# A change to a kernel

A Trainium2 kernel in raw Bass. Each change is traced through the code before it is run; then its result is given, and at the end why.

## The inputs

From the reference program:

~~~python
kernel_name = 'mk_adaln_d1_jaxref_r8_616be5'
~~~

The reference program's inputs, by name, type and shape:

~~~text
L0_attn_x: float32 [8, 512, 128]
L0_attn_Wq: float32 [128, 128]
L0_attn_Wk: float32 [128, 128]
L0_attn_Wv: float32 [128, 128]
L0_attn_Wo: float32 [128, 128]
L0_ffn_Wqkv: float32 [6, 128, 3072]
L0_ffn_q_scale: float32 [6, 64]
L0_ffn_k_scale: float32 [6, 64]
L0_ffn_Wo: float32 [6, 1024, 128]
L0_ffn_ln_g: float32 [6, 128]
L0_ffn_ln_b: float32 [6, 128]
L0_ffn_W1: float32 [6, 128, 682]
L0_ffn_b1: float32 [6, 682]
L0_ffn_W2: float32 [6, 341, 128]
L0_ffn_b2: float32 [6, 128]
L0_c: float32 [8, 128]
L0_wmod: float32 [128, 768]
~~~

## The kernel

This version passes the check below. Parts that the changes do not touch are left out, as marked.

~~~python
import concourse.bass as bass
from concourse import mybir
from contextlib import ExitStack
import numpy as np
BATCH, TOKENS, DIM = 8, 512, 128
P = 128
TILES = TOKENS // P
A_HEADS = 16
A_HDIM = DIM // A_HEADS
DEPTH, HEADS, HDIM, WINDOW = 6, 16, 64, 32
INNER = HEADS * HDIM
FF = int(DIM * 4 * 2 / 3)
# ... lines 13 to 16 left out
NSEQ = DEPTH * BATCH
MASKED = -1e30
FFC = [(0, 128), (128, 128), (256, FF - 256)]
VECS = 9
def constants():
# ... lines 22 to 28 left out
    out["a_rope"] = np.stack([cos.T[row] * root, sin.T[row] * root, cos.T[row], sin.T[row]], 1).astype(f)
# ... lines 30 to 54 left out
    first = bad | ((np.arange(P)[:, None] < WINDOW) & (b < WINDOW))
    m = np.concatenate([np.where(bad, MASKED, 0.0), np.where(first, MASKED, 0.0), causal, np.eye(P)], 1)
    out["masks"] = m.astype(mybir.dt.np(mybir.dt.bfloat16))
    return out
class Tally:
    def __init__(self, steady, keep=lambda e: True):
        self.steady = [e for e in steady if keep(e)]
        self.first = [e for e in self.steady if not e.endswith("'")]
        self.last = [e for e in self.steady if e.endswith("'")]
    def at(self, n, name):
        if isinstance(n, int) and n == 0:
            return self.first.index(name) + 1
# ... lines 67 to 96 stand in the diff
def bank_of(name):
    return FILLS.index(name) % 2
def program(nc, t_in, out):
    f32, f32r, bf16 = mybir.dt.float32, mybir.dt.float32r, mybir.dt.bfloat16
    ALU, ACT, AX = mybir.AluOpType, mybir.ActivationFunctionType, mybir.AxisListType
    def need(eng, sem, value):
        if not isinstance(value, int) or value > 0:
            eng.wait_ge(sem, value)
    ctx = ExitStack()
    with ctx:
# ... lines 107 to 111 left out
        resT = sb("resT", [P, BATCH, TOKENS])
# ... lines 113 to 118 left out
        vecs = sb("vecs", [P, VECS, DEPTH])
        x_attended = nc.dram_tensor("x_attended", (P, BATCH * TILES, DIM), f32, kind="Internal").ap()
        part_a(nc, t_in, alloc, need, x_attended, resT, ident, masks, causal_mask, ident_bf, mod, vecs)
        part_b(nc, t_in, alloc, need, resT, ident, win_mask, ident_bf, vecs)
        part_c(nc, out, alloc, need, x_attended, resT, ident, mod)
NEWTON = 3
RSQRT_STEPS = 1 + 3 * NEWTON
def rsqrt(nc, dve, x, y, t, sem, base):
    i32, ALU = mybir.dt.int32, mybir.AluOpType
    nc.vector.tensor_scalar(y.bitcast(i32), x.bitcast(i32), -0.5, float(0x5F3759DF), ALU.mult, ALU.add).then_inc(sem, 1)
    for i in range(NEWTON):
        dve.wait_ge(sem, base + 3 * i + 1)
        nc.vector.tensor_tensor(t, y, y, ALU.mult).then_inc(sem, 1)
        dve.wait_ge(sem, base + 3 * i + 2)
        nc.vector.scalar_tensor_tensor(t, t, -0.5, x, ALU.mult, ALU.mult).then_inc(sem, 1)
        dve.wait_ge(sem, base + 3 * i + 3)
        nc.vector.scalar_tensor_tensor(y, t, 1.5, y, ALU.add, ALU.mult).then_inc(sem, 1)
    dve.wait_ge(sem, base + RSQRT_STEPS)
def part_a(nc, t_in, alloc, need, x_attended, resT, ident, masks, causal_mask, ident_bf, mod, vecs):
# ... lines 138 to 140 left out
    with ctx:
        sb, ps, sem = alloc(ctx)
# ... lines 143 to 156 left out
        var = sb("var", [P, TILES])
# ... lines 158 to 160 left out
        cur = sb("cur", [P, 6])
# ... lines 162 to 200 left out
        def gfull(b, name):
            return b * NG + gens.index(name) + 1
# ... lines 203 to 210 left out
        def _(sp):
# ... lines 212 to 224 left out
            with nc.sync.Fori(0, BATCH) as b:
                sp.wait_ge(g_dve, (b + 1) * (NG - NA))
                tiles = bass.ds(b * TILES, TILES)
# ... lines 228 to 233 left out
        def _(pe):
# ... lines 235 to 251 left out
            with nc.tensor.Fori(0, BATCH) as b:
                def fill(name, body):
                    i = gens.index(name)
# ... lines 255 to 263 left out
                def project(w, src):
                    return lambda bank: nc.tensor.matmul(bank[:, :], w, src, start=True, stop=True)
                pe.wait_ge(nrm, b * 8 + 4)
                fill("h", transposes4(lambda j: xn[:, j, :]))
                s, v = gfree(b, gens.index("h"))
# ... lines 269 to 273 left out
                def values(bank):
                    for j in range(TILES):
                        last = nc.tensor.matmul(bank[:, j * P:(j + 1) * P], hT[:, j * P:(j + 1) * P],
                                                wT[:, 2, :], start=True, stop=True)
                    return last
# ... lines 279 to 288 left out
                def scores(i):
                    h, j = units[i]
                    g, hh = divmod(h, 4)
                    if j == 0 and hh == 0:
                        pe.wait_ge(*gfree(b, gens.index(f"g{2 * g + 1}")))
# ... lines 294 to 313 left out
                def weigh(i):
                    h, j = units[i]
                    if by_act[i]:
                        pe.wait_ge(t_act, b * act_count[-1] + act_count[i])
                    else:
                        pe.wait_ge(t_dve, b * dve_count[-1] + dve_count[i])
                    if i == 0:
                        pe.wait_ge(*gfree(b, gens.index("v")))
                    for k in range(j + 1):
                        last = nc.tensor.matmul(po[:, j * P + A_HDIM * h:j * P + A_HDIM * (h + 1)],
                                                probT[:, i % 2, k * P:(k + 1) * P],
                                                vtok[:, k, A_HDIM * h:A_HDIM * (h + 1)],
                                                start=(k == 0), stop=(k == j))
                    last.then_inc(o_full, 1)
# ... lines 328 to 344 left out
                pe.wait_ge(*gfree(b, gens.index("h2")))
        @block.scalar
        def _(act):
# ... lines 348 to 352 left out
            with nc.scalar.Fori(0, BATCH) as b:
# ... lines 354 to 373 left out
                for i, (h, j) in enumerate(units):
# ... lines 375 to 377 left out
                    nc.scalar.activation(prob[:, i % 3, 0:(j + 1) * P], sc[i % 3][:, 0:(j + 1) * P], ACT.Exp,
                                         bias=negmax[:, i:i + 1], accum_out=den[:, j, h:h + 1]).then_inc(e_d, 1)
# ... lines 380 to 383 left out
                fill("oT", oT[:, :], gen[gens.index("oT") % 2][:, :], ACT.Copy)
                fill("y", yT[:, :], gen[gens.index("y") % 2][:, :], ACT.Copy, scale=cur[:, 2:3])
                fill("h2", resT[:, bass.ds(b, 1), :], gen[gens.index("h2") % 2][:, :].rearrange("p (o t) -> p o t", o=1), ACT.Identity,
                     bias=cur[:, 3:4], scale=cur[:, 4:5])
        @block.vector
        def _(dve):
            nc.vector.memset(vecs[:, :, :], 0.0).then_inc(vec_z, 1)
            dve.wait_ge(ev_w, 1)
            for i in range(2):
                src = wT[:, i, :].rearrange("p (a two) -> p a two", two=2)
                dst = wT[:, 4 + i, :].rearrange("p (a two) -> p a two", two=2)
                nc.vector.tensor_scalar(dst[:, :, 0:1], src[:, :, 1:2], -1.0, None, ALU.mult).then_inc(rot_w, 1)
# ... lines 396 to 398 left out
            for i, (o, w) in enumerate(pieces):
                nc.vector.tensor_copy(vecs[0:w, i, :], sc[2][0:w, 8 * i:8 * i + DEPTH]).then_inc(vec_e, 1)
# ... lines 401 to 405 left out
            nc.vector.tensor_scalar(both, both, 1.0, None, ALU.add).then_inc(mod_d, 1)
            nc.vector.tensor_scalar(sgn[:, :, :], gates, 0.0, 2.0, ALU.is_ge, ALU.mult).then_inc(mod_d, 1)
            dve.wait_ge(mod_d, 2)
            nc.vector.tensor_scalar(sgn[:, :, :], sgn[:, :, :], -1.0, None, ALU.add).then_inc(mod_d, 1)
            dve.wait_ge(mod_d, 3)
            nc.vector.tensor_tensor(gates, gates, sgn[:, :, :], ALU.mult).then_inc(mod_d, 1)
            dve.wait_ge(mod_d, 4)
            nc.vector.scalar_tensor_tensor(gates, gates, 0.25, sgn[:, :, :], ALU.max, ALU.mult).then_inc(mod_d, 1)
            dve.wait_ge(mod_d, 5)
            dve.wait_ge(x_in, 16)
            with nc.vector.Fori(0, BATCH) as b:
                nc.vector.tensor_copy(cur[:, :].rearrange("p (m o) -> p m o", o=1), mod[:, :, bass.ds(b, 1)]).then_inc(cur_d, 1)
                def norm(half):
                    base = b * 18 + 9 * half
                    for j in range(TILES):
                        nc.vector.bn_stats(stats[:, j:j + 1, :], xtok[:, bass.ds(b * TILES + j, 1), :]).then_inc(st, 1)
# ... lines 422 to 426 left out
                    nc.vector.tensor_scalar(var[:, :].rearrange("p (t o) -> p t o", o=1), mv[:, :, 1:2], 1e-5, None,
                                            ALU.add).then_inc(st, 1)
                    dve.wait_ge(st, base + 9)
                    rsqrt(nc, dve, var[:, :], rstd[:, :], var_t[:, :], rstd_d, (b * 2 + half) * RSQRT_STEPS)
                    for j in range(TILES):
                        nc.vector.tensor_scalar(xn[:, j:j + 1, :], xtok[:, bass.ds(b * TILES + j, 1), :], mv[:, j, 0:1],
                                                rstd[:, j:j + 1], ALU.subtract, ALU.mult).then_inc(nrm, 1)
                norm(0)
                for c, (name, rname) in enumerate((("q", "qr"), ("k", "kr"))):
                    dve.wait_ge(g_fill, gfull(b, name))
                    nc.vector.tensor_tensor(rot1[:, c, :], gen[gens.index(name) % 2][:, :], rope[:, 2 * c, :],
                                            ALU.mult).then_inc(g_dve, 1)
                    dve.wait_ge(g_fill, gfull(b, rname))
                    nc.vector.tensor_tensor(rot2[:, c, :], gen[gens.index(rname) % 2][:, :], rope[:, 2 * c + 1, :],
                                            ALU.mult).then_inc(g_dve, 1)
                    dve.wait_ge(*gfree(b, gens.index(rname)))
                    nc.vector.tensor_tensor(rot1[:, c, :], rot1[:, c, :], rot2[:, c, :], ALU.add).then_inc(rope_a, 1)
                for c in range(2):
                    dve.wait_ge(hi_d, b * 2 + c + 1)
                    nc.vector.tensor_tensor(qk_lo[:, c, :], rot1[:, c, :], qk_hi[:, c, :].bitcast(f32),
                                            ALU.subtract).then_inc(lo_d, 1)
# ... lines 448 to 466 left out
                nc.vector.tensor_tensor(otok[:, :, :].rearrange("p t (h d) -> p t h d", h=A_HEADS),
                                        po[:, :].rearrange("p (t h d) -> p t h d", t=TILES, h=A_HEADS),
                                        rden[:, :, :].rearrange("p t (h o) -> p t h o", o=1).broadcast_to([P, TILES, A_HEADS, A_HDIM]),
                                        ALU.mult).then_inc(ot_d, 1)
                dve.wait_ge(g_fill, gfull(b, "yt"))
                xb = xtok[:, bass.ds(b * TILES, TILES), :]
                nc.vector.tensor_tensor(xb, gen[gens.index("yt") % 2][:, :].rearrange("p (t f) -> p t f", t=TILES), xb,
                                        ALU.add).then_inc(g_dve, 1)
                dve.wait_ge(*gfree(b, gens.index("yt")))
                dve.sem_inc(passed, 1)
                norm(1)
                dve.wait_ge(*gfree(b, gens.index("h2")))
def part_b(nc, t_in, alloc, need, resT, ident, win_mask, ident_bf, vecs):
# ... lines 480 to 482 left out
    with ctx:
        sb, ps, sem = alloc(ctx)
# ... lines 485 to 490 left out
        vec = sb("vec", [P, VECS])
# ... lines 492 to 501 left out
        var = sb("var_b", [P, 3, TILES])
# ... lines 503 to 516 left out
        x1 = sb("x1", [P, TOKENS])
        xs = sb("xs", [P, TOKENS])
        xc = sb("xc", [P, TOKENS])
# ... lines 520 to 523 left out
        ring = [ps(f"ring{i}", [P, 512]) for i in range(2)]
# ... lines 525 to 534 left out
        clamp_done = sem("clamp_done"); spread_done = sem("spread_done")
        rn_done = sem("rn_done"); qkn_done = sem("qkn_done"); rc_done = sem("rc_done"); rs_done = sem("rs_done")
        fill = sem("fill"); act_free = sem("act_free"); dve_free = sem("dve_free")
        scr_full = sem("scr_full"); max_done = sem("max_done"); sub_done = sem("sub_done")
        exp_done = sem("exp_done"); sum_done = sem("sum_done"); inv_done = sem("inv_done")
# ... lines 540 to 546 stand in the diff
        stage = [[(slice(0, 64), WINDOW, 0, half_tokens), (slice(64, P), WINDOW + 1, 0, half_tokens - 1)],
                 [(slice(0, 64), WINDOW + half_tokens, half_tokens, half_tokens),
                  (slice(64, P), WINDOW + half_tokens, half_tokens - 1, half_tokens)]]
        def pipelined(eng, engine, body):
            body(0, True, False)
            with engine.Fori(1, NSEQ) as n:
                body(n, True, True)
            body(NSEQ, False, True)
        def free_before(n, name):
            kind = FILL.first if isinstance(n, int) and n == 0 else \
                FILL.last if isinstance(n, int) and n == NSEQ else FILL.steady
            i = kind.index(name)
            for k in range(i - 1, -1, -1):
                if bank_of(kind[k]) == bank_of(name):
                    e = kind[k]
# ... lines 562 to 569 stand in the diff
            def load_qks(layer):
                for c, name in enumerate(("L0_ffn_q_scale", "L0_ffn_k_scale")):
                    sp.dma_start(qks[:, c, :], t_in[name][layer, :].broadcast_to([P, HDIM])).then_inc(qks_in, 16)
            load_qks(bass.ds(0, 1))
            def load_wo(layer):
                src = t_in["L0_ffn_Wo"][layer, :, :]
# ... lines 576 to 579 left out
            def load_ffn(layer):
                sp.dma_start(w1[:, :], t_in["L0_ffn_W1"][layer, :, :].rearrange("l p f -> p (l f)")).then_inc(w1_in, 16)
                w2v = t_in["L0_ffn_W2"]
                sp.dma_start(w2[:, 0:2, :], w2v[layer, 0:2 * P, :].rearrange("l (c p) f -> p (l c) f", p=P)).then_inc(w2_in, 16)
                sp.dma_start(w2[0:FF - 2 * P, 2, :], w2v[layer, 2 * P:FF, :].rearrange("l p f -> p (l f)")).then_inc(w2_in, 16)
# ... lines 585 to 587 left out
            load_wo(bass.ds(0, 1))
            load_ffn(bass.ds(0, 1))
            def body(n, cur, prev):
                for j in range(TILES):
                    if cur and j == 0:
                        sp.wait_ge(w_lo_done, BATCH + n)
                        src = wqkv[bass.ds((n // BATCH + 1) % DEPTH, 1), :, bass.ds((n % BATCH) * WCHUNK, WCHUNK)]
                        sp.dma_start(w_raw[:, :], src.rearrange("l p f -> p (l f)")).then_inc(raw_in, 16)
                        sp.wait_ge(rope_done, n * 3 + 3)
                        load_qks(bass.ds(((n + 1) // BATCH) % DEPTH, 1))
                    if cur and prev:
                        layer = bass.ds(n // BATCH, 1)
                        if j == 1:
                            sp.wait_ge(fill, FILL.at(n, "wo1'"))
                            load_wo(layer)
                        if j == 3:
                            sp.wait_ge(fill, FILL.at(n, "down'"))
                            load_ffn(layer)
                    if cur:
                        sp.wait_ge(act_free, ACT_FREE.at(n, f"V{j}1"))
                        sp.sem_inc(sp_passed, 1)
                        if j or prev:
                            sp.wait_ge(fill, FILL.at(n, f"O{(j - 1) % TILES}1" + ("" if j else "'")))
                        own, before = vown[:, j % 2, :, :, :], vown[:, 1 - j % 2, :, :, :]
                        for dst, k, rows, src, b in ((64, 0, 64, own[0:64], 1), (0, 0, 64, own[64:P], 1),
                                                     (32, 1, 96, own[0:96], 0), (0, 1, 32, before[96:P], 0),
                                                     (0, 2, 64, own[32:96], 1), (96, 2, 32, own[0:32], 1),
                                                     (64, 2, 32, before[96:P], 1)):
# ... lines 616 to 618 left out
        def _(pe):
            pe.wait_ge(zeroed, 6)
            def body(n, cur, prev):
                m = n - 1
                parity = (n // BATCH) % 2
                def begin(name):
                    need(pe, *free_before(n, name))
                    return ring[bank_of(name)]
# ... lines 627 to 630 left out
                def project(j, q, c):
                    if j == 0 and c == 0:
                        pe.wait_ge(x_lo_done, 2 + q * 4)
                        pe.wait_ge(w_lo_done, BATCH + q)
                    if j == 2 and c == 0:
                        pe.wait_ge(x_lo_done, 4 + q * 4)
                    xcols = slice(WINDOW + j * P, WINDOW + (j + 1) * P)
                    par = (q // BATCH) % 2
                    need(pe, qkn_done, q * 8 + 2 * j + c - 1)
                    for k in range(2):
                        off = c * INNER + k * 512
                        def cols(w, off=off):
                            return w[:, bass.ds(par, 1), off:off + 512]
                        last = split_product(proj[c][:, k * 512:(k + 1) * 512], xcols, cols)
                    last.then_inc(proj_full, 1)
                def values(t, b):
                    start = WINDOW + t * P
                    bank = begin(f"V{t}{b}")
                    def cols(w):
                        return w[:, bass.ds(parity, 1), 2 * INNER:3 * INNER].rearrange(
                            "p o (q h d) -> p (o q) h d", h=2, d=HDIM)[:, :, b, :]
                    split_product(bank[:, :], slice(start, start + P), cols).then_inc(fill, 1)
                def transpose_probs(t, mark):
                    pe.wait_ge(prob_done, (m if mark else n) * 4 + t + 1)
                    for i in range(2):
                        bank = begin(f"P{t}{i}{mark}")
# ... lines 657 to 659 left out
                def weigh(t, mark):
                    pe.wait_ge(act_free, ACT_FREE.at(n, f"P{t}1{mark}"))
                    pe.wait_ge(moved, ((m if mark else n) * 4 + t + 1) * 7 * 16)
                    for s in range(2):
                        bank = begin(f"O{t}{s}{mark}")[:, :].rearrange("p (q k) -> p q k", q=PAIRS)
                        pe.sem_inc(pe_passed, 1)
                        for p in range(PAIRS):
                            for w in range(4):
                                b = s ^ (w // 2)
                                k = (w % 2 == 0) * 2 + b - 1
                                v = vown[:, t % 2, 0, p, :] if k < 0 else vmoved[:, k, p, :]
                                last = nc.tensor.matmul(
                                    bank[32 * w:32 * w + 32, p, :], pT[64 * s:64 * s + 64, p, 32 * w:32 * w + 32],
                                    v[64 * s:64 * s + 64, :], start=True, stop=True)
                        last.then_inc(fill, 1)
                def turn(t, mark):
                    pe.wait_ge(act_free, ACT_FREE.at(n, f"O{t}1{mark}"))
                    for i in range(2):
                        bank = begin(f"Q{t}{i}{mark}")
                        for p in range(4):
                            last = nc.tensor.transpose(bank[:, p * P:(p + 1) * P],
                                                       otok[:, 4 * i + p, :, :].rearrange("p s d -> p (s d)"), ident[:, :])
                        last.then_inc(fill, 1)
                def feed_down():
                    pe.wait_ge(w2_in, n * 32)
                    pe.wait_ge(dve_free, DVE_FREE.at(n, "up5'"))
                    bank = begin("down'")
# ... lines 687 to 689 left out
                def transpose_qk(j, k):
                    for c in range(2):
                        if k == 0:
                            pe.wait_ge(add_done, n * 8 + 2 * j + c + 1)
                        bank = begin(f"T{j}{2 * k + c}")
                        for p in range(4):
                            o = (4 * k + p) * P
                            last = nc.tensor.transpose(bank[:, p * P:(p + 1) * P], rc[:, c, o:o + P], ident[:, :])
                        last.then_inc(fill, 1)
                def score(j, k):
                    pe.wait_ge(act_free, ACT_FREE.at(n, f"T{j}{2 * k + 1}"))
# ... lines 701 to 707 left out
                    for p in range(4 * k, 4 * k + 4):
                        for b in range(2):
                            for w in range(4):
                                s = b ^ (w // 2)
                                rows = slice(64 * b, 64 * b + 64)
# ... lines 713 to 718 left out
                if isinstance(n, int) and n == 0:
                    for c in range(2):
                        project(0, 0, c)
                def output(i):
                    pe.wait_ge(wo_in, n * 48)
                    pe.wait_ge(act_free, ACT_FREE.at(n, "Q31'"))
                    bank = begin(f"wo{i}'")
                    for p in range(PAIRS):
                        ot = oT[:, p, :].rearrange("p (t i k) -> p t i k", t=TILES, i=2)[:, :, i, :]
                        last = nc.tensor.matmul(bank[:, 0:TOKENS // 2], wo[:, i, p, :], ot, start=(p == 0),
                                                stop=(p == PAIRS - 1))
                    last.then_inc(fill, 1)
                def feed_up(first):
                    pe.wait_ge(w1_in, n * 16)
                    pe.wait_ge(h_done, m + 1)
                    for i in range(3):
                        o, w = FFC[i]
                        o += FF if first == 0 else 0
                        bank = begin(f"up{first + i}'")
                        nc.tensor.matmul(bank[0:w, :], w1[:, o:o + w], xc[:, :], start=True, stop=True).then_inc(fill, 1)
                for j in range(TILES):
# ... lines 740 to 753 stand in the diff
                        bank = begin("var'")
                        for i in range(TILES):
                            last = nc.tensor.matmul(bank[:, i:i + 1], xq[:, i * P:(i + 1) * P], mean_w[:, 0:1],
                                                    start=True, stop=True)
                        last.then_inc(fill, 1)
                    if cur:
                        score(j, 0)
                        values(j, 0)
# ... lines 762 to 773 stand in the diff
                        nc.tensor.matmul(bank[:, :], mean_w[:, :], xs[:, :], start=True, stop=True).then_inc(fill, 1)
                    if prev and j == 2:
                        pe.wait_ge(spread_done, m + 1)
                        bank = begin("spread'")
# ... lines 778 to 789 stand in the diff
            act.wait_ge(zeroed, 6)
            def stage_hi(seq, half):
                for rows, col, tok, width in stage[half]:
                    nc.scalar.activation(xa_hi[rows, col:col + width], resT[rows, seq, tok:tok + width],
                                         ACT.Copy).then_inc(x_hi_done, 1)
# ... lines 795 to 798 left out
            for s in range(BATCH):
                split_hi(slice(0, 1), slice(s * WCHUNK, (s + 1) * WCHUNK), (s + 1) * 16)
            stage_hi(slice(0, 1), 0)
            def body(n, cur, prev):
                m = n - 1
                def empty(name, dst, src=None):
                    act.wait_ge(fill, FILL.at(n, name))
                    nc.scalar.activation(dst, ring[bank_of(name)][:, :] if src is None else src, ACT.Copy).then_inc(act_free, 1)
# ... lines 807 to 810 left out
                if isinstance(n, int) and n == 0:
                    for c in range(2):
                        squares_of(0, 0, c)
                for j in range(TILES):
                    t, mark = (j - 1) % TILES, "'" if j == 0 else ""
                    on = prev if j == 0 else cur
                    ahead = (j + 1, n) if j < TILES - 1 else (0, n + 1)
                    def qk_out(k):
                        for c, dst in enumerate((qT[:, 4 * k:4 * k + 4, :],
                                                 kT[:, 4 * k:4 * k + 4, WINDOW + j * P:WINDOW + (j + 1) * P])):
                            name = f"T{j}{2 * k + c}"
                            empty(name, dst, ring[bank_of(name)][:, :].rearrange("p (q k) -> p q k", q=4))
                    def values_out(b):
                        name = f"V{j}{b}"
                        if b == 0:
                            need(act, moved, (n * 4 + j) * 7 * 16)
                        empty(name, vown[:, j % 2, b, :, :],
                              ring[bank_of(name)][:, :].rearrange("p (q d) -> p q d", q=PAIRS))
                    if prev and j == 3:
                        for i in range(3):
                            w = FFC[i][1]
                            act.wait_ge(fill, FILL.at(n, f"up{i}'"))
                            nc.scalar.activation(hid[0:w, i, :], ring[bank_of(f"up{i}'")][0:w, :], ACT.Gelu,
                                                 bias=vec[0:w, 6 + i:7 + i]).then_inc(act_free, 1)
                    if cur:
                        squares_of(*ahead, 0)
                        qk_out(0)
                        squares_of(*ahead, 1)
                    if prev and j == 1:
                        act.wait_ge(dve_free, DVE_FREE.at(n, "wo1'"))
                        nc.scalar.activation(xs[0:64, :], x1[0:64, :], ACT.Copy).then_inc(xs_done, 1)
                        nc.scalar.activation(xs[64:P, 1:TOKENS], x1[64:P, 0:TOKENS - 1], ACT.Copy).then_inc(xs_done, 1)
                    if cur:
                        qk_out(1)
                        values_out(0)
                    if on:
# ... lines 847 to 854 stand in the diff
                    if on:
                        for s in range(2):
# ... lines 857 to 862 stand in the diff
                                  ring[bank_of(name)][:, :].rearrange("p (q k) -> p q k", q=4))
                    if prev and j == 1:
                        act.wait_ge(dve_free, DVE_FREE.at(n, "mean'"))
                        nc.scalar.activation(xq, xc[:, :], ACT.Square).then_inc(xq_done, 1)
                    if prev and j == 2:
# ... lines 868 to 873 stand in the diff
                        split_hi(bass.ds((n // BATCH + 1) % 2, 1), bass.ds((n % BATCH) * WCHUNK, WCHUNK),
                                 (n + 1 + BATCH) * 16)
                    if cur and j == 2:
                        stage_hi(bass.ds((n + 1) % BATCH, 1), 0)
            pipelined(act, nc.scalar, body)
        @block.gpsimd
        def _(pool):
# ... lines 881 to 883 left out
            nc.gpsimd.memset(xs[:, 0:1], 0.0).then_inc(zeroed, 1)
            nc.gpsimd.memset(mean_w[:, :], 1.0 / DIM).then_inc(zeroed, 1)
            nc.gpsimd.memset(vown[:, 1, :, :, :], 0.0).then_inc(zeroed, 1)
            pool.wait_ge(consts_in, 16)
            def split_lo(parity, off, count):
# ... lines 889 to 896 stand in the diff
                    need(pool, rc_done, q * 8)
                    pool.wait_ge(qks_in, q * 32 + 32)
                    nc.gpsimd.tensor_tensor(rope[:, 0, :, :, :], rope0[:, 0, :, :, :],
                                            qks[:, :, :].rearrange("p (o c) d -> p o c d", o=1).broadcast_to([P, TILES, 2, HDIM]), ALU.mult).then_inc(rope_done, 1)
                    for s in range(2):
                        h, o = slice(32 * s, 32 * s + 32), slice(32 - 32 * s, 64 - 32 * s)
                        nc.gpsimd.tensor_tensor(rope[:, 1, :, :, h], rope0[:, 1, :, :, h],
                                                qks[:, :, o].rearrange("p (o c) d -> p o c d", o=1).broadcast_to([P, TILES, 2, HDIM // 2]), ALU.mult).then_inc(rope_done, 1)
                    pool.wait_ge(rope_done, q * 3 + 3)
                def turned_half(j, q):
                    for c in range(2):
# ... lines 908 to 913 left out
                        for s in range(2):
                            ins = nc.gpsimd.tensor_tensor(dst[:, :, s, :], src[:, :, 1 - s, :],
                                                          tab[:, :, s, :].broadcast_to([P, HEADS, HDIM // 2]),
                                                          ALU.mult)
                        ins.then_inc(rs_done, 1)
                if isinstance(n, int) and n == 0:
                    make_rope(0)
                    turned_half(0, 0)
                if cur:
                    for j in range(TILES):
# ... lines 924 to 926 left out
                        pool.wait_ge(inv_done, n * 4 + j + 1)
                        pr = prob[j % 2][:, :, :, :]
                        nc.gpsimd.tensor_tensor(
                            pr, pr, rinv[:, :, :].rearrange("p q (s o) -> p q s o", o=1).broadcast_to([P, PAIRS, 2, KEYS]),
# ... lines 931 to 936 stand in the diff
            dve.wait_ge(zeroed, 6)
            dve.wait_ge(consts_in, 16)
            def stage_lo(seq, half, count):
                for i, (rows, col, tok, width) in enumerate(stage[half]):
# ... lines 941 to 954 stand in the diff
                    dve.wait_ge(ss_done, q * 8 + 2 * j + 2)
                    nc.vector.tensor_scalar(ssum[:, :, :], ssum[:, :, :], 1e-24, None, ALU.max).then_inc(clamp_done, 1)
                    dve.wait_ge(clamp_done, q * 4 + j + 1)
                    rsqrt(nc, dve, ssum[:, :, :], rnorm[:, :, :], rtmp[:, :, :], rn_done, (q * 4 + j) * RSQRT_STEPS)
                def r3(ap):
                    return ap.rearrange("p (o t) -> p o t", o=1)
                def normalise(c, j, q):
                    u = q * 8 + 2 * j + c
                    need(dve, rs_done, u - 1)
                    nc.vector.tensor_tensor(
# ... lines 965 to 967 left out
                        ALU.mult).then_inc(qkn_done, 1)
                def straight_half(c, j, q):
# ... lines 970 to 972 left out
                    nc.vector.tensor_tensor(
                        rc[:, c, :].rearrange("p (h d) -> p h d", h=HEADS),
                        qkn[:, c, :].rearrange("p (h d) -> p h d", h=HEADS),
                        rope[:, 0, j, c:c + 1, :].broadcast_to([P, HEADS, HDIM]), ALU.mult).then_inc(rc_done, 1)
                def add_halves(c, j, q):
                    dve.wait_ge(rs_done, q * 8 + 2 * j + c + 1)
                    dve.wait_ge(rc_done, q * 8 + 2 * j + c + 1)
                    nc.vector.tensor_tensor(rc[:, c, :], rc[:, c, :], rs[:, c, :], ALU.add).then_inc(add_done, 1)
                def add_attention(i):
                    dve.wait_ge(fill, FILL.at(n, f"wo{i}'"))
                    def part(ap):
                        return ap.rearrange("p o (t i k) -> p (o t) i k", t=TILES, i=2)[:, :, i, :]
                    nc.vector.tensor_tensor(part(r3(x1[:, :])),
                                            ring[bank_of(f"wo{i}'")][:, 0:TOKENS // 2].rearrange("p (t k) -> p t k", t=TILES),
                                            part(resT[:, seq, :]), ALU.add).then_inc(dve_free, 1)
                if isinstance(n, int) and n == 0:
                    norms_of(0, 0)
                    for c in range(2):
                        normalise(c, 0, 0)
                        straight_half(c, 0, 0)
                    for c in range(2):
                        add_halves(c, 0, 0)
# ... lines 995 to 1004 stand in the diff
                          .then_inc(dve_free, 1)
                        dve.wait_ge(dve_free, DVE_FREE.at(n, "var'"))
                        rsqrt(nc, dve, var[:, 0, :], var[:, 1, :], var[:, 2, :], rstd_done, m * RSQRT_STEPS)
                        nc.vector.tensor_copy(dev, var[:, 1, :].rearrange("p (t o) -> p t o", o=1).broadcast_to([P, TILES, P]))\
                          .then_inc(spread_done, 1)
                    if cur:
                        dve.wait_ge(scr_full, n * 4 + j + 1)
                        nc.vector.tensor_reduce(rmax[:, :, :], scr[:, :, :, :], AX.X, ALU.max).then_inc(max_done, 1)
                        dve.wait_ge(max_done, n * 4 + j + 1)
                        nc.vector.tensor_tensor(
# ... lines 1015 to 1020 stand in the diff
                            name = f"up{3 + i}'"
                            dve.wait_ge(act_free, ACT_FREE.at(n, f"up{i}'"))
                            dve.wait_ge(fill, FILL.at(n, name))
                            nc.vector.scalar_tensor_tensor(hid[0:w, i, :], ring[bank_of(name)][0:w, :], vec[0:w, 3 + i:4 + i],
                                                           hid[0:w, i, :], ALU.add, ALU.mult).then_inc(dve_free, 1)
                    if cur:
                        dve.wait_ge(rn_done, (ahead[1] * 4 + ahead[0] + 1) * RSQRT_STEPS)
# ... lines 1028 to 1039 stand in the diff
                        need(dve, prob_done, n * 4 + j)
                        nc.vector.reciprocal(rinv[:, :, :], rsum[:, :, :]).then_inc(inv_done, 1)
                        for c in range(2):
                            dve.wait_ge(fill, FILL.at(n, f"T{j}{2 + c}"))
                            straight_half(c, *ahead)
                    if cur and j == 0:
                        stage_lo(bass.ds(n % BATCH, 1), 1, 2 + n * 4)
                    if cur and j == 2:
                        stage_lo(bass.ds((n + 1) % BATCH, 1), 0, 4 + n * 4)
# ... lines 1049 to 1064 stand in the diff
    ALU, ACT = mybir.AluOpType, mybir.ActivationFunctionType
    ctx = ExitStack()
    with ctx:
        sb, ps, sem = alloc(ctx)
        yt = [ps(f"yt{i}", [P, TOKENS]) for i in range(2)]
# ... lines 1070 to 1074 left out
        def _(act):
            for b in range(BATCH):
                nc.scalar.activation(resT[:, b, :], resT[:, b, :], ACT.Copy, scale=mod[:, 5, b:b + 1]).then_inc(scaled, 1)
        @block.tensor
        def _(pe):
            for b in range(BATCH):
                pe.wait_ge(scaled, b + 1)
                need(pe, added, b - 1)
                for j in range(TILES):
                    last = nc.tensor.transpose(yt[b % 2][:, j * P:(j + 1) * P], resT[:, b, j * P:(j + 1) * P], ident[:, :])
                last.then_inc(turned, 1)
        @block.vector
        def _(dve):
            for b in range(BATCH):
# ... lines 1089 to 1091 left out
                nc.vector.tensor_tensor(xb, yt[b % 2][:, :].rearrange("p (t f) -> p t f", t=TILES), xb, ALU.add).then_inc(added, 1)
        @block.sync
        def _(sp):
            for b in range(BATCH):
                tiles = slice(b * TILES, (b + 1) * TILES)
# ... lines 1097 to 1120 left out
~~~

## The check

Each version is built for the chip and then run in the instruction-level simulator with its race detector on. The run must end, and the outputs must be finite and agree with the reference within bounds. A version can fail by a data race, a semaphore race, a deadlock, NaN or inf, wrong values, a read of memory that it has not written, or a refusal by the build. The simulator fills memory that was never written with NaN and refuses most reads of bytes that still belong to an earlier tile.

## Change 1, to the kernel above

~~~diff
--- before.py
+++ after.py
@@ -67,30 +67,29 @@
         if isinstance(n, int) and n == NSEQ:
             return len(self.first) + (NSEQ - 1) * len(self.steady) + self.last.index(name) + 1
         return (n - 1) * len(self.steady) + len(self.first) + self.steady.index(name) + 1
-    def before(self, n, name):
-        if isinstance(n, int) and n == 0:
-            return 0
-        if isinstance(n, int) and n == NSEQ:
-            return len(self.first) + (NSEQ - 2) * len(self.steady) + self.steady.index(name) + 1
-        gap = len(self.steady) - self.steady.index(name)
-        assert name in self.first and gap == len(self.first) - self.first.index(name)
-        return (n - 1) * len(self.steady) + len(self.first) - gap + 1
+    def all_before(self, n):
+        if isinstance(n, int):
+            return 0 if n == 0 else len(self.first) + (n - 1) * len(self.steady)
+        return (n - 1) * len(self.steady) + len(self.first)
 def fill_order():
     out = []
     for j in range(TILES):
         t, pr = ((j - 1) % TILES, "'" if j == 0 else "")
-        out += {1: ["wo1'"], 3: [f"up{i}'" for i in range(3)]}.get(j, [])
-        out += [f"T{j}{i}" for i in range(4)]
+        out += [f"up{i}'" for i in range(3)] if j == 3 else []
+        out += ["wo0'"] if j == 1 else []
+        out += [f"T{j}0", f"T{j}1"]
+        out += ["wo1'"] if j == 1 else []
+        out += [f"T{j}2", f"T{j}3"]
         out += ["var'"] if j == 2 else []
-        out += [f"V{j}0", f"P{t}0{pr}", f"P{t}1{pr}", f"V{j}1"]
-        out += [f"up{i}'" for i in range(3, 6)] if j == 3 else []
+        out += [f"V{j}0", f"P{t}0{pr}", f"P{t}1{pr}"]
+        out += {0: [f"V{j}1"], 1: ["mean'"], 2: ["spread'"], 3: [f"up{i}'" for i in range(3, 6)]}[j]
         out += [f"O{t}{i}{pr}" for i in range(2)]
-        out += {1: ["mean'"], 2: ["spread'"], 3: ["down'"]}.get(j, [])
+        out += [f"V{j}1"] if j else []
         out += [f"Q{t}{i}{pr}" for i in range(2)]
-        out += ["wo0'"] if j == 0 else []
+        out += ["down'"] if j == 3 else []
     return out
 FILLS = fill_order()
-BY_VECTOR = ("wo0'", "wo1'", "mean'", "var'", "spread'", "up3'", "up4'", "up5'", "down'")
+BY_VECTOR = ("wo0'", "wo1'", "mean'", "var'", "spread'", "up3'", "up4'", "up5'")
 FILL = Tally(FILLS)
 ACT_FREE = Tally(FILLS, lambda e: e not in BY_VECTOR)
 DVE_FREE = Tally(FILLS, lambda e: e in BY_VECTOR)
@@ -540,7 +539,7 @@
         prob_done = sem("prob_done")
         xs_done = sem("xs_done"); xq_done = sem("xq_done"); rstd_done = sem("rstd_done")
         h_done = sem("h_done")
-        vec_done = sem("vec_done")
+        vec_done = sem("vec_done"); res_done = sem("res_done")
         block = ctx.enter_context(nc.Block())
         wqkv = t_in["L0_ffn_Wqkv"]
         half_tokens = TOKENS // 2
@@ -562,8 +561,7 @@
                     return (dve_free, DVE_FREE.at(n, e)) if e in BY_VECTOR else (act_free, ACT_FREE.at(n, e))
             if kind is FILL.first:
                 return act_free, 0
-            e = [x for x in FILL.steady if bank_of(x) == bank_of(name)][-1]
-            return act_free, ACT_FREE.before(n, e)
+            return act_free, ACT_FREE.all_before(n)
         @block.sync
         def _(sp):
             sp.dma_start(rope0[:, :, :, :, :], t_in["b_rope"]).then_inc(consts_in, 16)
@@ -740,14 +738,18 @@
                     t, mark = (j - 1) % TILES, "'" if j == 0 else ""
                     on = prev if j == 0 else cur
                     ahead = (j + 1, n) if j < TILES - 1 else (0, n + 1)
+                    if prev and j == 3:
+                        feed_up(0)
+                    if cur:
+                        project(*ahead, 0)
+                    if prev and j == 1:
+                        output(0)
+                    if cur:
+                        transpose_qk(j, 0)
+                        project(*ahead, 1)
                     if prev and j == 1:
                         output(1)
-                    if prev and j == 3:
-                        feed_up(0)
-                    if cur:
-                        project(*ahead, 0)
-                        transpose_qk(j, 0)
-                        project(*ahead, 1)
+                    if cur:
                         transpose_qk(j, 1)
                     if prev and j == 2:
                         pe.wait_ge(xq_done, m + 1)
@@ -762,12 +764,10 @@
                         score(j, 1)
                     if on:
                         transpose_probs(t, mark)
-                    if cur:
+                    if cur and j == 0:
                         values(j, 1)
                     if prev and j == 3:
                         feed_up(3)
-                    if on:
-                        weigh(t, mark)
                     if prev and j == 1:
                         pe.wait_ge(xs_done, n * 2)
                         bank = begin("mean'")
@@ -778,12 +778,14 @@
                         for i in range(TILES):
                             last = nc.tensor.transpose(bank[:, i * P:(i + 1) * P], dev[:, i, :], ident[:, :])
                         last.then_inc(fill, 1)
+                    if on:
+                        weigh(t, mark)
+                    if cur and j:
+                        values(j, 1)
+                    if on:
+                        turn(t, mark)
                     if prev and j == 3:
                         feed_down()
-                    if on:
-                        turn(t, mark)
-                    if prev and j == 0:
-                        output(0)
             pipelined(pe, nc.tensor, body)
         @block.scalar
         def _(act):
@@ -847,8 +849,9 @@
                         for i in range(2):
                             name = f"P{t}{i}{mark}"
                             empty(name, pT[:, 4 * i:4 * i + 4, :], ring[bank_of(name)][:, :].rearrange("p (q k) -> p q k", q=4))
-                    if cur:
+                    if cur and j == 0:
                         values_out(1)
+                    if cur:
                         act.wait_ge(sub_done, n * 4 + j + 1)
                         pr = prob[j % 2][:, :, :, :]
                         nc.scalar.activation(pr, pr, ACT.Exp).then_inc(exp_done, 1)
@@ -857,6 +860,9 @@
                             name = f"O{t}{s}{mark}"
                             empty(name, otok[:, :, s, :],
                                   ring[bank_of(name)][:, :].rearrange("p (q k) -> p q k", q=PAIRS))
+                    if cur and j:
+                        values_out(1)
+                    if on:
                         for i in range(2):
                             name = f"Q{t}{i}{mark}"
                             empty(name, oT[:, 4 * i:4 * i + 4, t * P:(t + 1) * P],
@@ -868,6 +874,10 @@
                         act.wait_ge(dve_free, DVE_FREE.at(n, "spread'"))
                         nc.scalar.activation(xc[:, :], xc[:, :], ACT.Identity, bias=vec[:, 1:2],
                                              scale=vec[:, 0:1]).then_inc(h_done, 1)
+                    if prev and j == 3:
+                        act.wait_ge(fill, FILL.at(n, "down'"))
+                        nc.scalar.activation(xc[:, :], ring[bank_of("down'")][:, :], ACT.Identity,
+                                             bias=vec[:, 2:3]).then_inc(act_free, 1)
                     if cur and j == 0:
                         stage_hi(bass.ds(n % BATCH, 1), 1)
                     if cur and j == 1:
@@ -889,8 +899,11 @@
                 pool.wait_ge(w_hi_done, count)
                 nc.gpsimd.tensor_tensor(w_lo[:, parity, off], w_raw[:, :].rearrange("p (o f) -> p o f", o=1),
                                         w_hi[:, parity, off].bitcast(f32), ALU.subtract).then_inc(w_lo_done, 1)
+            def load_vec(layer):
+                nc.gpsimd.tensor_copy(vec[:, :].rearrange("p (v o) -> p v o", o=1), vecs[:, :, layer]).then_inc(vec_done, 1)
             for s in range(BATCH):
                 split_lo(slice(0, 1), slice(s * WCHUNK, (s + 1) * WCHUNK), s + 1)
+            load_vec(slice(0, 1))
             def body(n, cur, prev):
                 def make_rope(q):
                     need(pool, rs_done, q * 8)
@@ -931,6 +944,13 @@
                             ALU.mult).then_inc(prob_done, 1)
                         if j == 1:
                             split_lo(bass.ds((n // BATCH + 1) % 2, 1), bass.ds((n % BATCH) * WCHUNK, WCHUNK), n + 1 + BATCH)
+                if prev:
+                    seq = bass.ds((n - 1) % BATCH, 1)
+                    pool.wait_ge(act_free, ACT_FREE.at(n, "down'"))
+                    nc.gpsimd.tensor_tensor(resT[:, seq, :], xc[:, :].rearrange("p (o t) -> p o t", o=1),
+                                            x1[:, :].rearrange("p (o t) -> p o t", o=1), ALU.add).then_inc(res_done, 1)
+                    if cur:
+                        load_vec(bass.ds(n // BATCH, 1))
             pipelined(pool, nc.gpsimd, body)
         @block.vector
         def _(dve):
@@ -941,14 +961,13 @@
                     dve.wait_ge(x_hi_done, count + i + 1)
                     nc.vector.tensor_tensor(xa_lo[rows, col:col + width], resT[rows, seq, tok:tok + width],
                                             xa_hi[rows, col:col + width].bitcast(f32), ALU.subtract).then_inc(x_lo_done, 1)
-            def load_vec(layer):
-                nc.vector.tensor_copy(vec[:, :].rearrange("p (v o) -> p v o", o=1), vecs[:, :, layer]).then_inc(vec_done, 1)
             stage_lo(slice(0, 1), 0, 0)
-            load_vec(slice(0, 1))
             def body(n, cur, prev):
                 m = n - 1
-                def norms_of(j, q):
+                def norms_of(j, q, between=False):
                     for c in range(2):
+                        if between:
+                            add_attention(c)
                         dve.wait_ge(sq_done, q * 8 + 2 * j + c + 1)
                         nc.vector.tensor_reduce(ssum[:, c, :], squares[:, :].rearrange("p (h d) -> p h d", h=HEADS),
                                                 AX.X, ALU.add).then_inc(ss_done, 1)
@@ -995,10 +1014,12 @@
                 seq = bass.ds(m % BATCH, 1)
                 for j in range(TILES):
                     ahead = (j + 1, n) if j < TILES - 1 else (0, n + 1)
-                    if prev and j == 1:
+                    if prev and j == 1 and not cur:
+                        dve.wait_ge(res_done, n - 1)
+                        add_attention(0)
                         add_attention(1)
                     if cur:
-                        norms_of(*ahead)
+                        norms_of(*ahead, j == 1 and prev)
                     if prev and j == 2:
                         dve.wait_ge(fill, FILL.at(n, "var'"))
                         nc.vector.tensor_scalar(var[:, 0, :], ring[bank_of("var'")][:, 0:TILES], 1e-5, None, ALU.add)\
@@ -1015,6 +1036,12 @@
                             prob[j % 2][:, :, :, :].rearrange("p q s k -> p s q k"), scr[:, :, :, :],
                             rmax[:, :, :].rearrange("p s (q o) -> p s q o", o=1).broadcast_to([P, 2, PAIRS, KEYS]),
                             ALU.subtract).then_inc(sub_done, 1)
+                    if prev and j == 1:
+                        dve.wait_ge(fill, FILL.at(n, "mean'"))
+                        nc.vector.tensor_tensor(xc[:, :], xs[:, :], ring[bank_of("mean'")][:, :], ALU.subtract).then_inc(dve_free, 1)
+                    if prev and j == 2:
+                        dve.wait_ge(fill, FILL.at(n, "spread'"))
+                        nc.vector.tensor_tensor(xc[:, :], xc[:, :], ring[bank_of("spread'")][:, :], ALU.mult).then_inc(dve_free, 1)
                     if prev and j == 3:
                         for i in range(3):
                             w = FFC[i][1]
@@ -1028,12 +1055,6 @@
                         normalise(0, *ahead)
                         dve.wait_ge(exp_done, n * 4 + j + 1)
                         nc.vector.tensor_reduce(rsum[:, :, :], prob[j % 2][:, :, :, :], AX.X, ALU.add).then_inc(sum_done, 1)
-                    if prev and j == 1:
-                        dve.wait_ge(fill, FILL.at(n, "mean'"))
-                        nc.vector.tensor_tensor(xc[:, :], xs[:, :], ring[bank_of("mean'")][:, :], ALU.subtract).then_inc(dve_free, 1)
-                    if prev and j == 2:
-                        dve.wait_ge(fill, FILL.at(n, "spread'"))
-                        nc.vector.tensor_tensor(xc[:, :], xc[:, :], ring[bank_of("spread'")][:, :], ALU.mult).then_inc(dve_free, 1)
                     if cur:
                         normalise(1, *ahead)
                         dve.wait_ge(sum_done, n * 4 + j + 1)
@@ -1049,16 +1070,6 @@
                     if cur:
                         for c in range(2):
                             add_halves(c, *ahead)
-                    if prev and j == 0:
-                        add_attention(0)
-                    if prev and j == 3:
-                        dve.wait_ge(fill, FILL.at(n, "down'"))
-                        nc.vector.scalar_tensor_tensor(resT[:, seq, :], r3(ring[bank_of("down'")][:, :]), vec[:, 2:3],
-                                                       r3(x1[:, :]), ALU.add, ALU.add).then_inc(dve_free, 1)
-                        if cur:
-                            dve.wait_ge(dve_free, DVE_FREE.at(n, "down'"))
-                            load_vec(bass.ds(n // BATCH, 1))
-                            dve.wait_ge(vec_done, n + 1)
             pipelined(dve, nc.vector, body)
 def part_c(nc, out, alloc, need, x_attended, resT, ident, mod):
     f32 = mybir.dt.float32
~~~

### Trace

1. Hunks in order.
- `Tally.before` gives way to `all_before(n)`. `fill_order` is rearranged: wo0' moves into j=1, wo1' between the T pairs, mean'/spread' ahead of O, V{j}1 behind O for j>0, down' to the end. `BY_VECTOR` loses down'.
- New semaphore `res_done`; `free_before` uses `all_before`.
- TensorE body: `output(0)`/`output(1)`, `values(j, 1)`, mean', spread', `feed_down` moved to match.
- ScalarE: `values_out(1)` moved for j>0; new drain of down' into `xc`.
- GpSimd: `load_vec` moves here; a new add `resT = xc + x1`.
- VectorE: `load_vec` and the down' step removed; `add_attention` goes inside `norms_of`; mean' and spread' moved earlier.

2. Fill list by index. j=0: T00 0, T01 1, T02 2, T03 3, V00 4, P30' 5, P31' 6, V01 7, O30' 8, O31' 9, Q30' 10, Q31' 11. j=1: wo0' 12, T10 13, T11 14, wo1' 15, T12 16, T13 17, V10 18, P00 19, P01 20, mean' 21, O00 22, O01 23, V11 24, Q00 25, Q01 26. j=2: T20-T23 27-30, var' 31, V20 32, P10 33, P11 34, spread' 35, O10 36, O11 37, V21 38, Q10 39, Q11 40. j=3: up0-2 41-43, T30-T33 44-47, V30 48, P20 49, P21 50, up3-5 51-53, O20 54, O21 55, V31 56, Q20 57, Q21 58, down' 59. The total is 60, even, so the bank parity holds from body to body.

3. Does TensorE issue in that order? At j=1: `output(0)`, `transpose_qk(j, 0)`, `output(1)`, `transpose_qk(j, 1)`, V10, P, mean', `weigh`, `values(j, 1)`, `turn`. At j=3: `feed_up(0)`, T, V30, P, `feed_up(3)`, O, V31, Q, `feed_down`. Both match. At n=48 only primed names remain: P, O, Q, wo0', wo1', mean', var', spread', up0-5, down'; this matches too.

4. Do the free counts follow their engines? ScalarE at j=3: up0-2, T30-T33, V30, P, O, V31, Q, down'. At j=0, `values_out(1)` precedes O, as V01 at 7 precedes 8. VectorE: wo0', wo1', mean', var', spread', up3-5. Both agree with the filtered lists.

5. `all_before`: the first list has 60-18=42 names, all ScalarE's. For n=1, T00 waits for 42. In steady bodies it waits for every ScalarE free of the earlier bodies, down' included; down' is index 59, bank 1, so T01 is protected. VectorE's last fill, up5' at 53 in bank 1, is followed by O21 at 55, which waits for it. At n=0, value 0 makes `need` skip the wait for a bank never used. The removed assertion guarded only the old formula.

6. Could j=1 lock up? VectorE starts `norms_of` with `add_attention(0)`, waiting for wo0'. TensorE reaches it after `project(2, c=0)`; wo0' needs Q31' and the free of Q30' from ScalarE at j=0. T11 (14) needs wo0' freed, which VectorE does first. ScalarE does squares c=0, then T10 and T11, then squares c=1, which may wait for VectorE's c=0 reduction. wo1' (15) waits for T10. VectorE then takes wo1', freeing T13 (17). ScalarE's xs copy waits for wo1' freed, which needs squares c=0 only. No cycle.

7. mean' needs xs and P00's free; P00 needs prob_done from tile 0. VectorE takes mean' after `sub_done`, whose `scr_full` TensorE supplied through both scores earlier. O01 (23) waits for mean' freed and VectorE needs nothing from O01. At j=2 spread' needs `spread_done`, issued before VectorE's `scr_full` wait; O11 (37) waits for spread' in bank 1. At j=3 up5' waits for up3', freed by VectorE after ScalarE's Gelu; up3' waits for P20, which ScalarE empties before its `sub_done` wait. All progress.

8. The copy queue: SP waits for V{j}1 and then O{j-1}1; both now come from the same TensorE j. Moves for tile j are needed by `weigh(j)` one j later. At j=3 SP waits for down' first; nothing before down' needs tile 3's moves, as `weigh(3)` is in the next body. `load_wo` waits for wo1', the later of the two `wo` readers.

9. Is `vec` safe without a `vec_done` wait? Loads: layer 0 before body 0; body n loads layer n//8 for body n+1, whose m is n. Write after read: `pool.wait_ge(act_free, ACT_FREE.at(n, "down'"))` follows ScalarE's last read `bias=vec[:, 2:3]`; VectorE's reads end at up5', and `feed_down` waits for `DVE_FREE.at(n, "up5'")`. Read after write: the next reader is ScalarE at j=2 of body n+1, behind P00, whose fill waited for prob_done (n+1)*4+1, a GpSimd instruction issued after the load. The Trainium skill warns that consecutive Pool instructions are no barrier between cores; yet each core takes its share in order and completion needs all eight cores, so the later increment implies the load is done. VectorE's up3 read comes after `h_done`, so it is covered as well.

10. Can the GpSimd add race on `x1` or `xc`? Body n+1 writes `x1` at j=1. Before that, at j=0, VectorE's `add_halves(c, 1, n+1)` waits `rs_done` (n+1)*8+3; body n's own turned halves reach only (n+1)*8+2 by the printed counts, so that increment follows the add in GpSimd's order. The exact call sits in left-out lines; the count fixes it. At n=48 no halves run, and `dve.wait_ge(res_done, n - 1)` waits for 47: bodies 1 to 47 make 47. `xc` is next written by VectorE at mean', later still.

11. ScalarE overwriting `xc` with down': its earlier readers are up0-5 matmuls, issued before down' on TensorE, whose matmuls complete in order; the wait on fill down' covers them. GpSimd waits for that write before reading. Its operands `xc`, `x1`, `resT` are all SBUF, so the ban on PSUM is kept.

12. `resT[m]`: read by `add_attention` in body n, which precedes down'. The next staging of that sequence is at body n+6, behind many GpSimd increments. In body n, staging touches n%8 and (n+1)%8, while the add writes (n-1)%8. Block ends separate part_c as far as the printed lines show.

13. VectorE's spread' multiply reads `xc` from its own mean': it waits on var', fed by `xq_done`, which ScalarE gave after `DVE_FREE.at(n, "mean'")`. In-order hazard closed. `xq` and `dev` are defined in left-out lines; an alias there cannot be judged.

14. Names: `add_attention` and `seq` are bound before `norms_of` calls them with `between` true; n=0 passes false. `r3` stays defined. The arithmetic is the same sum in another order.

15. Nothing found fails. The riskiest new access is GpSimd's late read of `x1` against the next body's `add_attention(0)`; `dve.wait_ge(rs_done, q * 8 + 2 * j + c + 1)` closes it, with `res_done` in the last body. The forecast is a pass, with left-out lines as the remaining doubt.

Verdict before the run: it passes the check (chance of passing: 86 in 100).

### Result

The version failed with a data race.

~~~text
RaceCondition: Single-core race (core 0)
READ(vec) without proper synchronization with prior op WRITE(vec) which is Pool instruction #1273, but this READ is only synchronized with Pool instructions through #1272.
Prior Instruction I-5394 :  PL TensorCopy out=[dt.float32@vec_set:[[9, 128], [1, 9]]] in=[dt.float32@vecs_set:R[Pool_tmp_5397][[54, 128], [6, 9]]]  update:S[vec_done]++1
Current Instruction I-5161 : ACT Activation wait:S[dve_free]>=381 out=[dt.float32@xc_set:[[512, 128], [1, 512]]] in=[dt.float32@xc_set:[[512, 128], [1, 512]], dt.float32@vec_set+1:[[9, 128], [1, 1]], dt.float32@vec_set:[[9, 128], [1, 1]], 0] func=ActivationFunctionType.Identity  update:S[h_done]++1
~~~

## Trying a fix

The message says that ScalarE's Identity activation, instruction I-5161, reads `vec` while ordered only after Pool instructions through #1272; the `TensorCopy` of `load_vec` is #1273. Its wait is `dve_free>=381`. `DVE_FREE` has 8 names per body and spread' is its fifth, so 381 = 47*8+5: n is 48, the last body. There `cur` is false, so P00 and the half-turns, which carry later Pool increments in steady bodies, do not run. `dve.wait_ge(res_done, n - 1)` reaches the add of body 47, issued just before `load_vec`. The change moved `load_vec` to GpSimd and dropped `dve.wait_ge(vec_done, n + 1)`. A repair must order the first read after `vec_done`, n = m + 1 loads. ScalarE's spread' step is that read; Gelu, down' and VectorE's up3' reads follow it.

~~~diff
--- before.py
+++ after.py
@@ -872,4 +872,5 @@
                         nc.scalar.activation(xq, xc[:, :], ACT.Square).then_inc(xq_done, 1)
                     if prev and j == 2:
+                        act.wait_ge(vec_done, m + 1)
                         act.wait_ge(dve_free, DVE_FREE.at(n, "spread'"))
                         nc.scalar.activation(xc[:, :], xc[:, :], ACT.Identity, bias=vec[:, 1:2],
~~~

One load precedes body 0 and bodies 1 to 47 add one each, so body n finds its load at count n, and 48 exist for the last body. The next increment follows ScalarE's down' free, hence the new wait, so neither a deadlock nor a semaphore race arises. VectorE inherits the order through `h_done` and up0' to up2'. A second fault at the last body or in left-out lines remains possible, but the printed `res_done` counts hold. Chance of passing: 88 in 100.

The patched version passed the check.

The pass confirms that the missing order on `vec_done` was the fault and that no second one lay behind it in this check; the patched version was not run on a chip. The wait cures the fault. In steady bodies it repeats an order that `prob_done` already gave, and it takes back no part of the change. A wait on VectorE before its spread' multiply would serve as well, since `dve_free` would carry it to ScalarE.

## Why change 1 failed

The deciding rule is the message's: a wait on one Pool compute instruction covers that one and Pool's earlier compute, not the next. The latest Pool instruction ordered before ScalarE's read in the last body was the add that stands just before `load_vec`.

Before the change VectorE loaded `vec` and waited for its own load, so its later `dve_free` increments carried that load to ScalarE.

The pair is really unordered, but bodies 40 to 47 all load layer 5, so the overwrite puts back the same bytes. By the code a chip would compute the same values; this was not run.

The trace in hindsight. Step 9 went wrong: "the next reader is ScalarE at j=2 of body n+1, behind P00, whose fill waited for prob_done (n+1)*4+1". That holds for steady bodies only. P00 carries no prime, so it is absent from body 48, as step 3 had already listed ("only primed names remain"). There TensorE's wait on `prob_done` is for P30', at `m*4+4` = 192, an increment issued before the load of body 47. The same step's "VectorE's up3 read comes after `h_done`, so it is covered as well" fails in body 48 too, since `h_done` there follows a read that is itself not ordered after the load.

Step 10 looked at the last body and found `res_done` 47, but asked only about `x1` and `xc`; it did not ask what GpSimd issues after that add. Listing every printed wait on `vec_done` would have shown none left after the last hunk removed `dve.wait_ge(vec_done, n + 1)`.

Step 14's "the same sum in another order" is wrong too, without effect here: both versions add the bias to the bank first and `x1` after that.

The recounts of steps 2, 5, 7 and 10 hold.

To carry over. When a buffer's load moves to another engine and its semaphore wait is removed, trace the ordering to the first reader separately in the drain body of a pipelined loop, and check that the wait found there covers the load: one that counts the load itself does, and where the load is a compute instruction, as here, so does one that counts a later compute instruction or drain of the engine that issued it; one that counts only an instruction before it does not.
